# A change to a kernel

A Trainium2 kernel in raw Bass. Each change is traced through the code before it is run; then its result is given, and at the end why.

## The inputs

The reference program's inputs, by name, type and shape:

~~~text
x: float32 [3125, 128]
src: int32 [103125]
dst: int32 [103125]
edge_attr_32: float32 [103125, 32]
edge_attr_64: float32 [103125, 64]
edge_weight: float32 [103125]
L0_gnn_weight: float32 [128, 128]
L0_gnn_bias: float32 [128]
L1_gnn_rad_w0: float32 [64, 256]
L1_gnn_rad_b0: float32 [256]
L1_gnn_rad_w1: float32 [256, 128]
L1_gnn_rad_b1: float32 [128]
L1_gnn_sph_w0: float32 [32, 256]
L1_gnn_sph_b0: float32 [256]
L1_gnn_sph_w1: float32 [256, 128]
L1_gnn_sph_b1: float32 [128]
L1_gnn_wq: float32 [128, 128]
L1_gnn_wk: float32 [128, 128]
L1_gnn_wv: float32 [128, 128]
~~~

## The kernel

This version passes the check below. Parts that the changes do not touch are left out, as marked.

~~~python
from contextlib import ExitStack
import concourse.bass as bass
from concourse import mybir
P = 128
WIN = 42
PARTS = 3
DIGITS = 64
TILES = 4
GE = P * TILES
HEADS, HD = 8, 16
RAD, SPH, HID = 64, 32, 256
EPS = 1e-5
# ... lines 13 to 17 left out
CHUNK = 4
LO = P
NARROW = 8
WIDE = 144
SPAN = 4
# ... lines 23 to 31 left out
class Step:
    def __init__(self, c, unroll=1, i=0, p=0, total=0):
        self.c, self.unroll, self.i, self.p, self.total = c, unroll, i, p, total
    @property
    def n(self):
        return self.i * self.unroll + self.c
    @property
    def tick(self):
        return self.p * self.total + self.n
    def before(self, k):
        return isinstance(self.n, int) and self.n < k
    def is_last(self, k=1):
        return isinstance(self.n, int) and self.n >= self.total - k
    def sub(self, r, j, total):
        return Step(self.c * r + j, self.unroll * r, self.i, self.p, total)
    def span(self, total):
        return Step((self.c + 1) // SPAN, max(1, self.unroll // SPAN), self.i, self.p, total)
    def slot(self, k):
        return self.c % k
    def round(self, k):
        per_pass = (self.total - self.slot(k) + k - 1) // k
        return self.p * per_pass + self.turn(k)
    def turn(self, k):
        return self.i * (self.unroll // k) + self.c // k
    def __add__(self, d):
        return Step(self.c + d, self.unroll, self.i, self.p, self.total)
    def __sub__(self, d):
        return self + (-d)
class MlpSemaphores:
    def __init__(self, sem, sems, w, ring):
# ... lines 62 to 67 left out
        self.s_w = sem(f"s_w_{w}")
        self.s_seed = sem(f"s_seed_{w}")
def run_steps(eng, total, step, p=0, unroll=UNROLL, last=LAST):
    turns = (total - FIRST - last) // unroll
    assert FIRST + turns * unroll + last == total and turns > 0
    for c in range(FIRST):
        step(Step(c, p=p, total=total))
    with eng.Fori(0, turns) as i:
        for j in range(unroll):
            step(Step(FIRST + j, unroll, i, p, total))
    for c in range(total - last, total):
        step(Step(c, p=p, total=total))
def at(eng, value):
# ... lines 81 to 83 left out
def build(nc, x, x_pad, src_idx, src_e, dst_e, dst_row, dst_first, cut_e, rad_t, sph_t, w_l0, b_l0, rad_w0, rad_b0,
          rad_w1, rad_b1, sph_w0, sph_b0, sph_w1, sph_b1, wq, wk, wv, out):
    N, D = x.shape
    NB = x_pad.shape[1]
    NP = NB * P
    G = dst_row.shape[0]
    COLS = G * TILES
    WINDOWS1, WINDOWS2 = NP // NARROW, -(-NP // WIN)
    QROWS = PARTS * WIN
    PAIRS = G // 2
    UNITS = (PAIRS + 1) // 2
    SPANS = (UNITS + 1) // SPAN
    COLS1 = UNITS * 2 * TILES
    DENSE = COLS - COLS1
    KEYS = NB * NARROW
    LEN, LEN1 = SPAN * 2 * TILES, FIRST * 2 * TILES
# ... lines 100 to 106 left out
    HI = NP // DIGITS
    with ExitStack() as ctx:
        def sb(name, shape, dt=F32):
            return ctx.enter_context(nc.sbuf_tensor(name, shape, dt))
        def sem(name):
            return ctx.enter_context(nc.semaphore(name))
# ... lines 113 to 117 left out
        w_d = nc.dram_tensor("w_d", (PAIRS * P, TILES * D), F32).ap()
        q_d = nc.dram_tensor("q_d", (NP + WIN, PARTS, D), BF16).ap()
        acc = sb("acc", [P, NP + WIDE])
        nodes = sb("nodes", [P, NB, D])
        arena = sb("arena", [P, RING2 * TILES * 2 * D])
        count = sb("count", [P, 2 * NB * WIDE])
        late = sb("late", [P, 3 * 2 * GE + GE])
        idx = sb("idx", [P, 4, 2 * TILES], I32)
        onehot = sb("onehot", [P, 2, 2 * TILES, WIN])
# ... lines 127 to 136 left out
        relrow0 = sb("relrow0", [PAIRS, 2, GE])
        relrow = sb("relrow", [PAIRS, 2, GE], BF16)
        base_f = sb("base_f", [P, PAIRS])
        base_i = sb("base_i", [1, PAIRS], I32)
# ... lines 141 to 146 left out
        span_f = sb("span_f", [1, SPANS])
        span_i = sb("span_i", [1, SPANS], I32)
# ... lines 149 to 155 left out
        iota_win = sb("iota_win", [P, WIN])
        iota_part = sb("iota_part", [P, 1])
        iota_row = sb("iota_row", [1, WIN, PARTS])
# ... lines 159 to 182 left out
        def part(tile, at, n):
            return tile[:, at:at + n], at + n
        def part_bf(tile, at, n):
            return tile[:, at:at + n // 2].bitcast(BF16), at + n // 2
        def part_i(tile, at, n):
            return tile[:, at:at + n].bitcast(I32), at + n
        prod, to = part(late, 0, 2 * TILES * D)
        prod = prod.rearrange("p (k f) -> p k f", k=2)
        msg, to = part(late, to, 2 * TILES * D)
        msg = msg.rearrange("p (k t f) -> p k t f", k=2, t=TILES)
# ... lines 193 to 201 left out
        dst_rowi = dst_rowi[0:PAIRS, :].rearrange("p (k e) -> p k e", k=2)
        base_bi, to = part_i(late, to, PAIRS)
        gath1, to = part(arena, 0, 4 * TILES * D)
        gath1 = gath1.rearrange("p (k f) -> p k f", k=4)
        xs_sb, to = part(arena, to, NB * D)
        xs_sb = xs_sb.rearrange("p (b f) -> p b f", b=NB)
        check, to = part(arena, to, COLS + 2 * DENSE)
        src_i, to = part_i(arena, to, COLS)
        dig_i, _ = part_i(arena, 0, 2 * COLS)
        dig_i = dig_i.rearrange("p (k e) -> p k e", k=2)
        hi_hot, to = part_bf(arena, 0, 4 * HI * DEG_COLS)
        hi_hot = hi_hot.rearrange("p (k t a) -> p k t a", k=4, t=DEG_COLS)
        lo_hot, to = part_bf(arena, 4 * TILES * D, 4 * DIGITS * DEG_COLS)
        lo_hot = lo_hot.rearrange("p (k t a) -> p k t a", k=4, t=DEG_COLS)
        dig, to = part_bf(acc, 0, 4 * DEG_STEPS * DEG_COLS)
        dig = dig.rearrange("p (j c k) -> p j c k", j=2, k=2)
        gath2 = arena[:, :].rearrange("p (k f) -> p k f", k=RING2)
        counts = count[:, :].rearrange("p (k h w) -> p k h w", k=2, h=NB)
        x_t, to = part(count, 0, 2 * CHUNK * P)
        x_t = x_t.rearrange("p (k f) -> p k f", k=2)
        q_rest, to = part(count, to, CHUNK * D)
        q_parts, to = part_bf(count, to, 4 * 3 * CHUNK * D)
        q_parts = q_parts.rearrange("p (k t f) -> p k t f", k=4, t=3)
        x_raw = hid[:, :, :, :].rearrange("p a b c -> p (a b c)")[:, 0:NB * D].rearrange("p (b f) -> p b f", b=NB)
        kv_out = arena[:, 0:4 * CHUNK * 2 * D].rearrange("p (c b f) -> p c b f", c=4, b=CHUNK)
        def blocks(c):
            return range(CHUNK * c, min(NB, CHUNK * (c + 1)))
        bank = [ctx.enter_context(nc.psum_tensor(f"bank{i}", [P, 512], F32)) for i in range(8)]
# ... lines 230 to 239 stand in the diff
        s_const = sem("s_const")
        s_part = sem("s_part")
        s_whi = sem("s_whi")
        s_pre = sem("s_pre")
        s_set = sem("s_set")
        s_viol = sem("s_viol")
        s_hot = sem("s_hot")
        s_degmm = sem("s_degmm")
        s_degp = sem("s_degp")
        s_xsa = sem("s_xsa")
        s_xs = sem("s_xs")
        s_b1 = sem("s_b1")
        s_bias = sem("s_bias")
        s_biasc = sem("s_biasc")
        s_pass1 = sem("s_pass1")
        s_fill = sem("s_fill")
        s_batch = sem("s_batch")
        s_count = sem("s_count")
        s_add = sem("s_add")
        s_span = sem("s_span")
        s_wide = sem("s_wide")
        s_zero = sem("s_zero")
        s_tile = sem("s_tile")
        s_idx1 = sems("s_idx1_", 4)
        s_gath1 = sems("s_gath1_", 4)
        s_hot1 = sem("s_hot1")
        s_sum1 = sem("s_sum1")
        s_acc1 = sem("s_acc1")
# ... lines 268 to 297 left out
        mlp1, mlp2 = MlpSemaphores(sem, sems, 1, 2), MlpSemaphores(sem, sems, 2, 3)
# ... lines 299 to 307 left out
        s_msg = sem("s_msg")
        s_sum2 = sem("s_sum2")
        s_acc2 = sem("s_acc2")
# ... lines 311 to 330 left out
        def groups2(s):
            return [s.sub(4, j, G) for j in range(4) if not s.is_last() or j < 2]
        def pairs2(s):
            return [s.sub(2, j, PAIRS) for j in range(2) if not s.is_last() or j < 1]
        def mlps2(s):
            return [s.sub(3, j, MLPS2) for j in range(3) if not s.is_last() or j < 1]
        @block.sync
        def _(sp):
# ... lines 339 to 350 left out
            def load_features(m, mlp, group):
                edge, k = at(sp, group.n * GE), m.slot(mlp.ring)
                if not m.before(mlp.ring):
                    sp.wait_ge(mlp.s_lo, (m - mlp.ring).tick + 1)
                sp.dma_start(xraw[:, k, 0, :], rad_t[:, ds(edge, GE)]).then_inc(mlp.s_x[k], 16)
                for j in range(2):
                    sp.dma_start(xraw[j * SPH:(j + 1) * SPH, k, 1, :], sph_t[:, ds(edge, GE)]).then_inc(mlp.s_x[k], 16)
            def load_idx(pair, s_idx, s_gath, ring):
                first = at(sp, pair.n * 2)
                if not pair.before(4):
                    for j in range(2):
                        old = (pair - 4).sub(2, j, 2 * pair.total)
                        sp.wait_ge(s_gath[old.slot(ring)], (old.turn(ring) + 1) * 16 * TILES)
                sp.dma_start(idx[:, pair.slot(4), :].rearrange("p (j t) -> p j t", j=2),
                             src_idx[:, ds(first, 2), :]).then_inc(s_idx[pair.slot(4)], 16)
            def store_weights(s):
                row = at(sp, s.n * P)
# ... lines 368 to 370 left out
            def sweep1(s):
                load_idx(s, s_idx1, s_gath1, 4)
                load_features(s, mlp1, s.sub(4, 0, G))
                if not s.before(3):
                    store_weights(s - 3)
                if s.is_last():
# ... lines 377 to 379 left out
            with sp.Fori(0, n_pass1) as p:
                steps1(sp, sweep1, p)
                sp.wait_ge(s_acc1, p * UNITS + UNITS)
# ... lines 383 to 388 left out
            for c in range(CHUNKS):
                n, rows = len(blocks(c)), slice(blocks(c)[0] * P, (blocks(c)[-1] + 1) * P)
                sp.wait_ge(s_projc, blocks(c)[-1] // 2 + 1)
                sp.dma_start(kv_d[rows, :].rearrange("(b p) f -> p b f", p=P),
                             kv_out[:, c % 4, 0:n, :]).then_inc(s_kvt[c % 4], 16)
                sp.wait_ge(s_lo, c + 1)
                for part in range(PARTS):
                    sp.dma_start(q_d[rows, part, :].rearrange("(b p) f -> p b f", p=P),
                                 q_parts[:, c % 4, part, 0:n * D].rearrange("p (b f) -> p b f", f=D)
                                 ).then_inc(s_qt[c % 4], 16)
                    if c == 1:
                        sp.dma_start(q_d[NP:NP + WIN, part, :],
                                     q_parts[0:WIN, 1, part, 0:D]).then_inc(s_qt[1], 16)
            def load_rows(pair):
                a, h = pair.slot(2), slice(2 * pair.slot(2), 2 * pair.slot(2) + 2)
                first = at(sp, pair.n * 2)
                if not pair.before(2):
                    sp.wait_ge(s_hott, (pair - 2).tick * 2 + 2)
                sp.dma_start(relrow_sb[:, h, :],
                             relrow_d[ds(first, 2), :].partition_broadcast(P)).then_inc(s_rr[a], 16)
                base = sp.value_load(base_i[0:1, ds(pair.n, 1)], min_val=0, max_val=NP - 1)
                if not pair.before(2):
                    sp.wait_ge(s_q, (pair - 2).tick * 2 + 2)
                first = at(sp, base * PARTS)
                sp.dma_start(qwin[0:QROWS, a, :],
                             q_d.rearrange("n t f -> (n t) f")[ds(first, QROWS), :]).then_inc(s_qw[a], 16)
            def load_weights(s):
                row = at(sp, s.n * P)
                if not s.before(2):
                    sp.wait_ge(s_qkw, (s - 2).sub(4, 0, G).tick + 1)
                sp.dma_start(w_sb[:, s.slot(2), :], w_d[ds(row, P), :]).then_inc(s_wload[s.slot(2)], 16)
            def sweep2(s):
                mlps, first = mlps2(s), s.sub(4, 0, G)
                if s.before(1):
                    for pair in pairs2(s):
                        load_idx(pair, s_idx2, s_gath2, RING2)
                    for j, m in enumerate(mlps):
                        load_features(m, mlp2, first + j + 1)
# ... lines 427 to 435 left out
                for j, pair in enumerate(pairs2(s)):
                    load_idx(pair, s_idx2, s_gath2, RING2)
                    load_rows(pair)
                    if j == 0:
                        load_features(mlps[0], mlp2, first + 1)
                        load_weights(s)
                        if not s.is_last():
                            load_features(mlps[1], mlp2, first + 2)
                    else:
                        load_features(mlps[2], mlp2, first + 3)
            with sp.Fori(0, n_pass2) as p:
                steps2(sp, sweep2, p)
                sp.wait_ge(s_acc2, p * PAIRS + PAIRS)
# ... lines 449 to 461 left out
        def _(pool):
            pool.iota(check[:, 0:KEYS], [[1, KEYS]], base=0, channel_multiplier=0,
# ... lines 464 to 467 left out
            pool.iota(iota_win[:, :], [[1, WIN]], base=0, channel_multiplier=0,
                      allow_small_or_imprecise_dtypes=True).then_inc(s_const, 1)
            pool.iota(iota_row[:, :, :], [[PARTS, WIN], [0, PARTS]], base=0, channel_multiplier=0,
# ... lines 471 to 476 left out
            pool.affine_select(out=ident[:, :], in_=ident[:, :], compare_op=ALU.not_equal, fill=1.0, base=0,
# ... lines 478 to 491 left out
            step(pool.tensor_tensor(rel[:, :].rearrange("p (g t) -> p g t", t=2 * TILES),
                                    dst_f[:, :].rearrange("p (g t) -> p g t", t=2 * TILES),
                                    base_f[:, :].unsqueeze(2).to_broadcast([P, PAIRS, 2 * TILES]), ALU.subtract))
# ... lines 495 to 511 left out
            assert 2 + whole == SPANS
            step_wait(v)
            step(pool.tensor_copy(check[:, 0:COLS], rel[:, :]))
            step(pool.tensor_scalar(check[:, COLS:COLS + DENSE], near[:, :], (WIN - 0.4) / NARROW, None, ALU.mult))
            v = step(pool.tensor_scalar(check[:, COLS + DENSE:COLS + 2 * DENSE], coff[:, :],
                                        (WIN - 0.4) / (WIDE - NARROW + 1), None, ALU.mult))
# ... lines 518 to 555 left out
            def sweep1(s):
                pool.wait_ge(s_idx1[s.slot(4)], s.round(4) * 16 + 16)
                for j in range(2):
                    if not s.before(2):
                        pool.wait_ge(s_sum1, (s - 2).tick + 1)
                    gather(s, j, s_idx1, s_gath1, gath1, xs_d, D)
            def sweep2(s):
                for pair in pairs2(s):
                    pool.wait_ge(s_idx2[pair.slot(4)], pair.round(4) * 16 + 16)
                    for j in range(2):
                        group = pair.sub(2, j, G)
                        if not group.before(RING2):
                            pool.wait_ge(s_msg, (group - RING2).tick + 1)
# ... lines 569 to 574 left out
            with pool.Fori(0, n_pass1) as p:
                steps1(pool, sweep1, p)
                pool.wait_ge(s_acc1, p * UNITS + UNITS)
                start_over(s_gath1, 2 * UNITS, s_again[0])
# ... lines 579 to 582 left out
            with pool.Fori(0, n_pass2) as p:
                steps2(pool, sweep2, p)
                pool.wait_ge(s_acc2, p * PAIRS + PAIRS)
                start_over(s_gath2, G, s_again[1])
        @block.scalar
        def _(act):
# ... lines 589 to 625 left out
            act.activation(b1_full[:, :], bank[4][:, 0:D], ACT.Copy).then_inc(s_biasc, 1)
            act.wait_ge(s_biasc, 1)
            def seed_bias(w_ps, mlp):
                act.activation(w_ps.rearrange("p (t f) -> p t f", t=TILES),
                               b1_full[:, :].unsqueeze(1).to_broadcast([P, TILES, D]), ACT.Copy).then_inc(mlp.s_seed, 1)
            def split_hi(s, mlp):
                k = s.slot(mlp.ring)
                act.wait_ge(mlp.s_x[k], (s.round(mlp.ring) + 1) * 48)
                if not s.before(2):
                    act.wait_ge(mlp.s_l1, ((s - 2).tick + 1) * 4)
                act.activation(xsplit[0:RAD, s.slot(2), :, :], xraw[:, k, :, :], ACT.Copy).then_inc(mlp.s_hi, 1)
            def silu(s, mlp):
                hid_ps = hid1_ps if mlp is mlp1 else hid2_ps
                for c in range(4):
                    act.wait_ge(mlp.s_l1, s.tick * 4 + c + 1)
                    if c == 0 and not s.before(2):
                        act.wait_ge(mlp.s_w, (s - 2).tick + 1)
                    act.activation(hid[:, s.slot(2), c, :], hid_ps[s.sub(4, c, 4 * s.total).slot(len(hid_ps))][:, :], ACT.Silu,
                                   bias=b0[:, c:c + 1]).then_inc(mlp.s_silu, 1)
            def activate(s, mlp):
                if s.before(1):
                    split_hi(s, mlp)
                    split_hi(s + 1, mlp)
                    silu(s, mlp)
                if not s.is_last(2):
                    split_hi(s + 2, mlp)
                if not s.is_last():
                    silu(s + 1, mlp)
            def sweep1(s):
                activate(s, mlp1)
                act.wait_ge(mlp1.s_w, s.tick + 1)
                if not s.before(2):
                    act.wait_ge(s_wstore[s.slot(2)], ((s - 2).round(2) + 1) * 16)
                act.activation(w_sb[:, s.slot(2), :], w1_ps[0][:, :], ACT.Copy).then_inc(s_wcopy, 1)
                if not s.is_last():
                    act.wait_ge(s_wcopy, s.tick + 1)
                    seed_bias(w1_ps[0][:, :], mlp1)
                if s.c % SPAN == SPAN - 1:
                    clear_counts(s.span(SPANS) - 1)
                if s.is_last():
                    clear_counts(s.span(SPANS))
# ... lines 667 to 670 left out
            with act.Fori(0, n_pass1) as p:
# ... lines 672 to 674 left out
                act.wait_ge(s_acc1, p * UNITS + UNITS)
# ... lines 676 to 684 left out
            def copy_transposes(c):
# ... lines 686 to 689 left out
                act.activation(x_t[:, c % 2, cols], bank[2 + c % 2][:, cols], ACT.Copy).then_inc(s_trc, 1)
            def q_hi(c):
# ... lines 692 to 695 left out
                act.activation(q_parts[:, c % 4, 0, cols], bank[4 + c % 2][:, cols], ACT.Copy).then_inc(s_hi, 1)
# ... lines 697 to 700 left out
            def copy_kv(c):
                if c >= 4:
                    act.wait_ge(s_kvt[c % 4], c // 4 * 16)
                for b in blocks(c)[::2]:
                    n = min(2, NB - b)
                    act.wait_ge(s_proj, b + n)
                    act.activation(kv_out[:, c % 4, b % CHUNK:b % CHUNK + n, :].rearrange("p b f -> p (b f)"),
                                   bank[6 + b // 2 % 2][:, 0:n * 2 * D], ACT.Copy).then_inc(s_projc, 1)
# ... lines 709 to 723 left out
            def sweep2(s):
                first = s.sub(4, 0, G)
                for j, m in enumerate(mlps2(s)):
                    activate(m, mlp2)
                    if not m.before(1) and not m.is_last():
                        group = first + (j or -1)
                        act.wait_ge(s_qkw, group.tick + 1)
                        seed_bias(w2_ps[(m - 1).slot(2)][:, :], mlp2)
            with act.Fori(0, n_pass2) as p:
                steps2(act, sweep2, p)
                act.wait_ge(s_acc2, p * PAIRS + PAIRS)
# ... lines 735 to 741 left out
        def _(pe):
            def count_src(s):
                b = s.slot(4)
                pe.wait_ge(s_hot, s.n + 1)
                for t in range(DEG_COLS):
                    half = t % 2 * DIGITS
                    mm = pe.matmul(bank[1][half:half + DIGITS, 0:HI], lo_hot[:, b, t, :], hi_hot[:, b, t, :],
                                   start=(isinstance(s.n, int) and s.n == 0 and t < 2),
                                   stop=(isinstance(s.n, int) and s.n == DEG_STEPS - 1 and t >= DEG_COLS - 2),
                                   skip_group_check=True)
                mm.then_inc(s_degmm, 1)
# ... lines 753 to 755 left out
            pe.matmul(bank[0][:, 0:1], ones[:, :], small[:, 2:3], start=True, stop=True).then_inc(s_viol, 1)
            for c in range(DEG_LOOP, DEG_STEPS):
                count_src(Step(c, total=DEG_STEPS))
            pe.wait_ge(s_pre, PRE.passes)
            n_pass1, n_pass2 = passes(pe, 1), passes(pe, 2)
            pe.wait_ge(s_wts, WEIGHTS)
            pe.wait_ge(s_set, SET.all)
            pe.wait_ge(s_whi, 2)
            pe.wait_ge(s_b1, 16)
            pe.matmul(bank[4][:, :], ones_bf[:, :], b1_bf[:, :], start=True, stop=True).then_inc(s_bias, 1)
            pe.wait_ge(s_biasc, 1)
            def layer1(s, mlp, chunks=range(4)):
                b, hid_ps = s.slot(2), hid1_ps if mlp is mlp1 else hid2_ps
                k = len(hid_ps)
                if 0 in chunks:
                    pe.wait_ge(mlp.s_lo, s.tick + 1)
                for c in chunks:
                    if not s.before(1) or c >= k:
                        pe.wait_ge(mlp.s_silu, s.tick * 4 + c + 1 - k)
                    to = hid_ps[s.sub(4, c, 4 * s.total).slot(k)][:, :]
                    m, cols = c // 2, slice((c % 2) * P, (c % 2) * P + P)
                    mm = pe.matmul(to, w0_hi[:, m, cols], xsplit[:, b, m, :], start=True, stop=(m == 1))
# ... lines 778 to 784 stand in the diff
                    if s.before(seeded):
                        pe.matmul(w_ps[:, :], ones_bf[:, :], b1_bf[:, :], start=True, stop=False, skip_group_check=True)
                    else:
                        earlier = Step(s.c - seeded, s.unroll, s.i, s.p, s.total - seeded)
                        pe.wait_ge(mlp.s_seed, earlier.tick + 1)
                for c in chunks:
                    pe.wait_ge(mlp.s_silu, s.tick * 4 + c + 1)
# ... lines 792 to 820 stand in the diff
                if not batch.before(2):
                    pe.wait_ge(s_add, (batch - 2).tick * 2 + 2)
                for t in range(2):
                    mm = pe.matmul(count_ps[j % 2][:, t * KEYS:(t + 1) * KEYS], low_hot[:, 2 * j + t, :],
                                   key_hot[:, 2 * j + t, :], start=True, stop=True, skip_group_check=True)
                mm.then_inc(s_count, 1)
            def sum_span(k, tiles):
                pe.wait_ge(s_add, tiles)
                for h in range(NB):
                    mm = pe.matmul(span_ps, xs_sb[:, h, :], counts[:, k.slot(2), h, :], start=(h == 0),
                                   stop=(h == NB - 1), skip_group_check=True)
                mm.then_inc(s_span, 1)
            def sweep1(s):
                dense = not s.is_last()
                if s.before(1):
                    layer1(s, mlp1)
                else:
                    pe.wait_ge(s_wcopy, s.tick)
                if not dense:
                    pe.wait_ge(s_acc1, s.tick)
                    sum_span(s.span(SPANS), (s.p + 1) * DENSE)
                if dense:
                    count_batch(s, 0)
                    layer1(s + 1, mlp1)
                    count_batch(s, 1)
# ... lines 846 to 856 stand in the diff
                pe.wait_ge(s_acc1, p * UNITS + UNITS)
                pe.wait_ge(s_again[0], p + 1)
                pe.wait_ge(s_wide, p * SPANS + SPANS)
                pe.wait_ge(s_wcopy, p * UNITS + UNITS)
            def convolve(c):
                if c >= 2:
                    pe.wait_ge(s_row, blocks(c - 2)[-1] + 1)
                for b in blocks(c):
                    at = b % CHUNK * D
                    mm = pe.matmul(bank[c % 2][:, at:at + D], acc[:, b * P:(b + 1) * P], w_l0_sb[:, :],
                                   start=True, stop=True, skip_group_check=True)
                mm.then_inc(s_conv, 1)
            def transpose(c):
                if c >= 2:
                    pe.wait_ge(s_trc, c - 1)
                for b in blocks(c):
                    pe.wait_ge(s_norm, b + 1)
                    at = b % CHUNK * P
                    mm = pe.transpose(bank[2 + c % 2][:, at:at + P], nodes[:, b, :], ident[:, :])
                mm.then_inc(s_tr, 1)
            def project(c):
                pe.wait_ge(s_trc, c + 1)
                if c >= 2:
                    pe.wait_ge(s_rest, c - 1)
                for b in blocks(c):
                    at = b % CHUNK * P
                    mm = pe.matmul(bank[4 + c % 2][:, at:at + D], x_t[:, c % 2, at:at + P], wqkv[:, 0:D],
                                   start=True, stop=True, skip_group_check=True)
                mm.then_inc(s_projq, 1)
                for b in blocks(c):
                    if b >= 4 and b % 2 == 0:
                        pe.wait_ge(s_projc, b // 2 - 1)
                    at, to = b % CHUNK * P, b % 2 * 2 * D
                    pe.matmul(bank[6 + b // 2 % 2][:, to:to + 2 * D], x_t[:, c % 2, at:at + P], wqkv[:, D:3 * D],
                              start=True, stop=True, skip_group_check=True).then_inc(s_proj, 1)
            convolve(0)
            convolve(1)
            for c in range(CHUNKS):
                if c + 2 < CHUNKS:
                    convolve(c + 2)
                transpose(c)
                if c >= 1:
                    project(c - 1)
            project(CHUNKS - 1)
            pe.wait_ge(s_projc, (NB + 1) // 2)
            def expand_q(g):
                pair, j = Step(g.c // 2, max(1, g.unroll // 2), g.i, g.p, PAIRS), g.slot(2)
                pe.wait_ge(s_hott, g.tick + 1)
                if j == 0:
                    pe.wait_ge(s_qw[pair.slot(2)], (pair.round(2) + 1) * 16)
                if not g.before(2):
                    pe.wait_ge(s_qk, (g - 2).tick + 1)
                for t in range(TILES):
                    to, edges = q_ps[j][:, t * D:(t + 1) * D], slice(t * P, (t + 1) * P)
# ... lines 911 to 957 stand in the diff
            for c in range(CHUNKS):
                if c >= 2:
                    pe.wait_ge(s_frow, c - 1)
                for b in blocks(c):
                    at = b % CHUNK * P
                    mm = pe.transpose(bank[c % 2][:, at:at + P], acc[:, b * P:(b + 1) * P], ident[:, :])
                mm.then_inc(s_ftr, 1)
        @block.vector
        def _(dve):
            done = [0]
            def pre(ins):
                done[0] += 1
                ins.then_inc(s_pre, 1)
                return done[0]
            def pre_wait(v):
                dve.wait_ge(s_pre, v)
            def pair_bcast(row):
                return row.unsqueeze(2).to_broadcast([P, PAIRS, 2 * TILES])
            def by_pair(t):
                return t.rearrange("p (g t) -> p g t", t=2 * TILES)
            dve.wait_ge(s_const, 3)
            dve.wait_ge(s_src, 16)
# ... lines 980 to 987 left out
            def hots(s):
                b = s.slot(4)
                if not s.before(4):
# ... lines 991 to 1003 left out
            v = pre(dve.tensor_scalar(small[:, 0:1], small[:, 0:1], WIN - 0.5, None, ALU.is_gt))
# ... lines 1005 to 1008 left out
            for c in range(DEG_LOOP, DEG_LOOP + 4):
                hots(Step(c, total=DEG_STEPS))
            dve.wait_ge(s_viol, 1)
            v = pre(dve.tensor_scalar(small[:, 3:4], bank[0][:, 0:1], 0.5, None, ALU.is_lt))
# ... lines 1013 to 1018 left out
            for c in range(DEG_LOOP + 4, DEG_STEPS):
                hots(Step(c, total=DEG_STEPS))
            dve.wait_ge(s_degmm, DEG_STEPS)
            for own, half in ((deg, 0), (deg_odd, DIGITS)):
                by_half = bank[1][half:half + DIGITS, 0:HI].rearrange("p (b h) -> p h b", h=2)
# ... lines 1024 to 1046 left out
            v_rb = pre(dve.tensor_scalar(small[0:PAIRS, 4:5], relrow0[:, 0, 0:1], small[0:PAIRS, 3:4], None, ALU.mult))
            pre(dve.tensor_scalar(span_f[:, :], span_f[:, :], small[0:1, 3:4], None, ALU.mult))
            pre(dve.tensor_scalar(coff_i[:, :], coff[0:1, :], small[0:1, 3:4], None, ALU.mult))
            pre(dve.tensor_scalar(small[:, 5:6], small[:, 3:4], float(WIN - NARROW), float(NARROW), ALU.mult, ALU.add))
# ... lines 1051 to 1054 left out
            pre(dve.tensor_scalar(relrow0[:, :, :], relrow0[:, :, :], small[0:PAIRS, 4:5], None, ALU.subtract))
# ... lines 1056 to 1079 left out
            def start_pass2(p):
                dve.tensor_scalar(relrow[:, :, :], relrow0[:, :, :], off[0:PAIRS, 0:1], float(PARTS),
# ... lines 1082 to 1085 left out
                dve.tensor_scalar(off[:, :], off[:, :], float(WIN), None, ALU.add).then_inc(s_pass2, 1)
                dve.wait_ge(s_pass2, p * 4 + 4)
            def one_hot(s):
                at = rel[:, ds(s.n * 2 * TILES, 2 * TILES)].unsqueeze(2).to_broadcast([P, 2 * TILES, WIN])
                nodes_in = iota_win[:, :].unsqueeze(1).to_broadcast([P, 2 * TILES, WIN])
                return dve.tensor_tensor(onehot[:, s.slot(2), :, :], at, nodes_in, ALU.is_equal)
            def split_lo(s, mlp):
                dve.wait_ge(mlp.s_hi, s.tick + 1)
                dve.tensor_tensor(xsplit[RAD:P, s.slot(2), :, :], xraw[:, s.slot(mlp.ring), :, :],
                                  xsplit[0:RAD, s.slot(2), :, :].bitcast(F32), ALU.subtract).then_inc(mlp.s_lo, 1)
            def load(row, first, n, most):
                _, values = nc.values_load_multi_w_load_instructions(
                    row[0:1, ds(first, n)], engines=[mybir.EngineType.DVE], min_val=0, max_val=most,
                    skip_runtime_bounds_check_because="the rows hold node numbers and offsets checked against the width")
                return values
            def add_window(base, width, ps, s_sum, value, s_acc, tick):
                dve.wait_ge(s_sum, value)
                here = acc[:, ds(base, width)]
                dve.tensor_tensor(here, here, ps, ALU.add).then_inc(s_acc, 1)
# ... lines 1105 to 1110 left out
            def add_counts(s, j, t, offset):
                tile, span = s.sub(2 * TILES, 2 * j + t, DENSE), s.span(SPANS)
                if t == 0:
                    dve.wait_ge(s_count, s.sub(BATCHES, j, BATCHES * (UNITS - 1)).tick + 1)
                if not tile.before(1):
                    dve.wait_ge(s_add, tile.tick)
                if j == 0 and t == 0 and s.c % SPAN == SPAN - 1 and not span.before(2):
                    dve.wait_ge(s_zero, (span - 2).tick + 1)
                here = counts[:, span.slot(2), :, ds(offset, NARROW)]
                dve.tensor_tensor(here, here, count_ps[j % 2][:, t * KEYS:(t + 1) * KEYS].rearrange("p (h w) -> p h w", h=NB),
                                  ALU.add).then_inc(s_add, 1)
            def sweep1(s):
                dense, more = not s.is_last(), not s.is_last(2)
                closing = s.c % SPAN == SPAN - 1
                if s.before(1):
                    one_hot(s).then_inc(s_hot1, 1)
                    split_lo(s, mlp1)
                    split_lo(s + 1, mlp1)
                    for j in range(BATCHES):
                        hots(s, j)
                bases = load(base_i, s.n, 1, NP - 1)
                offsets = load(coff_i, s.n * 2 * TILES, 2 * TILES, WIDE - NARROW) if dense else None
                def batch(j):
                    for t in range(2 if dense else 0):
# ... lines 1135 to 1139 left out
                if more:
                    split_lo(s + 2, mlp1)
                if closing:
                    add_span(s.span(SPANS) - 1, load(span_i, (s.span(SPANS) - 1).n, 1, NP - 1)[0])
                batch(2)
                if dense:
                    if not s.before(1):
                        dve.wait_ge(s_sum1, s.tick)
                    one_hot(s + 1).then_inc(s_hot1, 1)
                if s.is_last():
                    base = load(span_i, s.span(SPANS).n, 1, NP - 1)[0]
                    dve.wait_ge(s_acc1, s.tick)
                    add_span(s.span(SPANS), base)
                    dve.wait_ge(s_wide, s.span(SPANS).tick + 1)
                if closing:
                    dve.wait_ge(s_wide, s.span(SPANS).tick)
                if not s.before(1):
                    dve.wait_ge(s_acc1, s.tick)
                add_window(bases[0], WIN, sum1_ps, s_sum1, s.tick + 1, s_acc1, s.tick)
                batch(3)
            def add_span(k, base):
                add_window(base, WIDE, span_ps, s_span, k.tick + 1, s_wide, k.tick)
            dve.wait_ge(s_fill, 2)
            with dve.Fori(0, n_pass1) as p:
                start_pass1(p)
                steps1(dve, sweep1, p)
                dve.wait_ge(s_wide, p * SPANS + SPANS)
                dve.wait_ge(s_zero, p * SPANS + SPANS)
# ... lines 1168 to 1186 left out
            def layer0_row(b):
                if b % CHUNK == 0:
                    dve.wait_ge(s_conv, b // CHUNK + 1)
                at = b % CHUNK * D
                dve.scalar_tensor_tensor(out=nodes[:, b, :], in0=bank[b // CHUNK % 2][:, at:at + D],
# ... lines 1192 to 1199 left out
            def split_q(c):
# ... lines 1201 to 1204 left out
                dve.tensor_tensor(q_rest[:, cols], bank[4 + c % 2][:, cols], q_parts[:, c % 4, 0, cols],
# ... lines 1206 to 1222 left out
            def pair_of(g):
                return Step(g.c // 2, max(1, g.unroll // 2), g.i, g.p, PAIRS)
            def kv(g):
                return gath2[:, g.slot(RING2), :].rearrange("p (t c f) -> p t c f", t=TILES, c=2)
            def one_hot_t(g):
# ... lines 1228 to 1230 left out
                if not g.before(2):
# ... lines 1232 to 1234 left out
            def times_k(g):
                j = g.slot(2)
                dve.wait_ge(s_gath2[g.slot(RING2)], (g.turn(RING2) + 1) * 16 * TILES)
                dve.wait_ge(s_q, g.tick + 1)
                if not g.before(2):
# ... lines 1240 to 1242 left out
            def times_w(g, s=None, m=None):
# ... lines 1244 to 1248 left out
                else:
                    dve.wait_ge(mlp2.s_w, m.tick + 1)
                    w = w2_ps[m.slot(2)][:, :]
                dve.tensor_tensor(prod[:, j, :], prod[:, j, :], w, ALU.mult).then_inc(s_qkw, 1)
            def head_sums(g):
                j = g.slot(2)
                dve.wait_ge(s_qkw, g.tick + 1)
                dve.tensor_reduce(red[:, j, :, :].rearrange("p t h -> p (t h)"),
                                  prod[:, j, :].rearrange("p (h d) -> p h d", d=HD), AX.X, ALU.add).then_inc(s_red, 1)
            def times_cutoff(g):
                j = g.slot(2)
                weight = cut[:, ds(g.n * TILES, TILES)].unsqueeze(2).to_broadcast([P, TILES, HEADS])
                dve.wait_ge(s_red, g.tick + 1)
                dve.tensor_tensor(alpha[:, j, :, :], red[:, j, :, :], weight, ALU.mult).then_inc(s_al, 1)
            def message(g):
                j = g.slot(2)
                a = alpha[:, j, :, :].unsqueeze(3).to_broadcast([P, TILES, HEADS, HD])
                dve.wait_ge(s_al, g.tick + 1)
                if not g.before(2):
                    dve.wait_ge(s_sum2, (g - 2).tick + 1)
                dve.tensor_tensor(msg[:, j, :, :].rearrange("p t (h d) -> p t h d", d=HD),
                                  kv(g)[:, :, 1, :].rearrange("p t (h d) -> p t h d", d=HD), a,
                                  ALU.mult).then_inc(s_msg, 1)
# ... lines 1272 to 1278 stand in the diff
                if s.before(1):
                    split_lo(m[0], mlp2)
                    one_hot(pairs[0])
                    one_hot_t(g)
                    one_hot_t(g + 1)
                    times_k(g)
                    split_lo(m[1], mlp2)
                    one_hot_t(g + 2)
                    bases = load(base_i, 0, 1, NP - 1)
                else:
                    bases = load(base_i, s.n * 2 - 1, 2, NP - 1)
                    times_w(g - 1, m=m[0] - 1)
                times_w(g, s=s)
                if not s.before(1):
                    head_sums(g - 1)
                if not last:
                    split_lo(m[2], mlp2)
                if not s.before(1):
                    times_cutoff(g - 1)
                times_k(g + 1)
                if not s.before(1):
                    message(g - 1)
                head_sums(g)
                if not last:
                    one_hot_t(g + 3)
                times_cutoff(g)
                message(g)
                times_w(g + 1, m=m[0])
# ... lines 1307 to 1318 stand in the diff
                split_lo(m[2] + 1, mlp2)
                one_hot_t(g + 4)
# ... lines 1321 to 1330 stand in the diff
                one_hot(pairs[1] + 1)
                times_k(g + 4)
            pre_wait(v_off)
            dve.wait_ge(s_clear, 1)
            dve.wait_ge(s_part, 16)
            with dve.Fori(0, n_pass2) as p:
                start_pass2(p)
                steps2(dve, sweep2, p)
                dve.wait_ge(s_acc2, p * PAIRS + PAIRS)
                dve.wait_ge(s_again[1], p + 1)
            def layer1_row(b):
                if b % CHUNK == 0:
                    c = b // CHUNK
                    rows = nodes[:, b:blocks(c)[-1] + 1, :].rearrange("p b f -> p (b f)")
                    dve.wait_ge(s_ftr, c + 1)
                    dve.tensor_tensor(rows, rows, bank[c % 2][:, 0:len(blocks(c)) * D], ALU.add).then_inc(s_frow, 1)
            for c in range(CHUNKS):
                statistics(c, layer1_row, s_frow, lambda b: b // CHUNK + 1, s_fbn, s_fmv)
                variance(c, s_fmv, s_fvar)
                if c >= 1:
                    scale_and_shift(c - 1, s_fstd, s_finv, s_fshift)
            scale_and_shift(CHUNKS - 1, s_fstd, s_finv, s_fshift)
# ... lines 1353 to 1407 left out
~~~

## The check

Each version is built for the chip and then run in the instruction-level simulator with its race detector on. The run must end, and the outputs must be finite and agree with the reference within bounds. A version can fail by a data race, a semaphore race, a deadlock, NaN or inf, wrong values, a read of memory that it has not written, or a refusal by the build. The simulator fills memory that was never written with NaN and refuses most reads of bytes that still belong to an earlier tile.

## Change 1, to the kernel above

~~~diff
--- before.py
+++ after.py
@@ -230,10 +230,10 @@
         hid1_ps, hid2_ps = bank[0:4], bank[0:3]
         w1_ps, w2_ps = bank[4:5], bank[3:5]
         count_ps = bank[5:7]
-        sum1_ps = bank[7][:, 2 * WIN:3 * WIN]
-        span_ps = bank[7][:, 5 * WIN:5 * WIN + WIDE]
+        sum1_ps = bank[7][:, 0:WIN]
+        span_ps = bank[7][:, WIN:WIN + WIDE]
         q_ps = bank[5:7]
-        sum2_ps = bank[7][:, 2 * WIN:3 * WIN]
+        sum2_ps = bank[7][:, 0:2 * WIN].rearrange("p (k n) -> p k n", k=2)
         s_dst = sem("s_dst")
         s_src = sem("s_src")
         s_wts = sem("s_wts")
@@ -778,7 +778,7 @@
                     if m == 0:
                         mm = pe.matmul(to, w0_lo[:, m, cols], xsplit[:, b, m, :], start=False, stop=True)
                     mm.then_inc(mlp.s_l1, 1)
-            def layer2(s, mlp, w_ps, chunks=range(4)):
+            def layer2(s, mlp, w_ps, chunks=range(4), sums=None):
                 b = s.slot(2)
                 seeded = 1 if mlp is mlp1 else 2
                 if 0 in chunks:
@@ -792,29 +792,26 @@
                     for t in range(TILES):
                         mm = pe.matmul(w_ps[:, t * D:(t + 1) * D], hid[:, b, c, t * P:(t + 1) * P], w1[:, c, :],
                                        start=False, stop=(c == 3), skip_group_check=True)
-                if 3 in chunks:
-                    mm.then_inc(mlp.s_w, 1)
-            def add_tile(rows, b, k):
-                first = k if k + 2 < 2 * TILES else k - 2
-                at = 2 * WIN - (k - first) * WIN
-                return pe.matmul(bank[7][:, at:at + 3 * WIN], rows,
-                                 onehot[:, b, first:first + 3, :].rearrange("p t n -> p (t n)"), start=(k == 0),
-                                 stop=(k == 2 * TILES - 1), skip_group_check=True)
-            def sum1(s):
-                b = s.slot(2)
-                pe.wait_ge(s_hot1, s.tick + 1)
-                if not s.before(1):
-                    pe.wait_ge(s_acc1, s.tick)
-                if s.c % SPAN == SPAN - 1:
-                    pe.wait_ge(s_wide, (s.span(SPANS) - 1).tick + 1)
-                if s.is_last():
-                    pe.wait_ge(s_wide, s.span(SPANS).tick + 1)
-                for j in range(2):
-                    k = 2 * b + j
-                    pe.wait_ge(s_gath1[k], (s.turn(2) + 1) * 16 * TILES)
-                    for t in range(TILES):
-                        mm = add_tile(gath1[:, k, t * D:(t + 1) * D], b, j * TILES + t)
-                mm.then_inc(s_sum1, 1)
+                        if c == 3 and t == TILES - 1:
+                            mm.then_inc(mlp.s_w, 1)
+                        if sums and t % 2 == 1:
+                            sums(2 * c + t // 2)
+            def sum1_tile(s, k):
+                b, j, t = s.slot(2), k // TILES, k % TILES
+                if k == 0:
+                    pe.wait_ge(s_hot1, s.tick + 1)
+                    if not s.before(1):
+                        pe.wait_ge(s_acc1, s.tick)
+                    if s.c % SPAN == SPAN - 1:
+                        pe.wait_ge(s_wide, (s.span(SPANS) - 1).tick + 1)
+                    if s.is_last():
+                        pe.wait_ge(s_wide, s.span(SPANS).tick + 1)
+                if t == 0:
+                    pe.wait_ge(s_gath1[2 * b + j], (s.turn(2) + 1) * 16 * TILES)
+                mm = pe.matmul(sum1_ps, gath1[:, 2 * b + j, t * D:(t + 1) * D], onehot[:, b, k, :], start=(k == 0),
+                               stop=(k == 2 * TILES - 1), skip_group_check=True)
+                if k == 2 * TILES - 1:
+                    mm.then_inc(s_sum1, 1)
             def count_batch(s, j):
                 batch = s.sub(BATCHES, j, BATCHES * (UNITS - 1))
                 pe.wait_ge(s_batch, batch.tick + 1)
@@ -846,11 +843,9 @@
                 if s.c % SPAN == SPAN - 1:
                     pe.wait_ge(s_acc1, s.tick)
                     sum_span(s.span(SPANS) - 1, s.sub(2 * TILES, 0, DENSE).tick)
-                layer2(s, mlp1, w1_ps[0])
+                layer2(s, mlp1, w1_ps[0], sums=lambda k: sum1_tile(s, k))
                 if dense:
                     count_batch(s, 2)
-                sum1(s)
-                if dense:
                     count_batch(s, 3)
             with pe.Fori(0, n_pass1) as p:
                 steps1(pe, sweep1, p)
@@ -911,47 +906,58 @@
                     mm = pe.matmul(to, onehot_t[0:QROWS, j, edges], qwin[0:QROWS, pair.slot(2), :], start=True, stop=True,
                                    skip_group_check=True)
                 mm.then_inc(s_q, 1)
+            def sum2_tile(g, t):
+                pair, j = Step(g.c // 2, max(1, g.unroll // 2), g.i, g.p, PAIRS), g.slot(2)
+                if t == 0:
+                    pe.wait_ge(s_msg, g.tick + 1)
+                    if j == 0 and not pair.before(2):
+                        pe.wait_ge(s_acc2, pair.tick - 1)
+                mm = pe.matmul(sum2_ps[:, pair.slot(2), :], msg[:, j, t, :], onehot[:, pair.slot(2), j * TILES + t, :],
+                               start=(j == 0 and t == 0), stop=(j == 1 and t == TILES - 1), skip_group_check=True)
+                if t == TILES - 1:
+                    mm.then_inc(s_sum2, 1)
             def sum2(g):
-                pair, j = Step(g.c // 2, max(1, g.unroll // 2), g.i, g.p, PAIRS), g.slot(2)
-                pe.wait_ge(s_msg, g.tick + 1)
-                if j == 0 and not pair.before(1):
-                    pe.wait_ge(s_acc2, pair.tick)
                 for t in range(TILES):
-                    mm = add_tile(msg[:, j, t, :], pair.slot(2), j * TILES + t)
-                mm.then_inc(s_sum2, 1)
-            def mlp_group(m, group):
+                    sum2_tile(g, t)
+            def mlp_group(m, group, sums):
                 if not m.is_last():
                     layer1(m + 1, mlp2, range(3))
                 w_ps = w2_ps[m.slot(2)]
                 if not m.before(2):
                     pe.wait_ge(s_qkw, (group - (2 if m.slot(3) == 2 else 3)).tick + 1)
-                layer2(m, mlp2, w_ps, range(1))
+                layer2(m, mlp2, w_ps, range(1), sums)
                 if not m.is_last():
                     layer1(m + 1, mlp2, range(3, 4))
-                layer2(m, mlp2, w_ps, range(1, 4))
+                layer2(m, mlp2, w_ps, range(1, 4), sums)
             def sweep2(s):
                 mlps, first = mlps2(s), s.sub(4, 0, G)
                 if s.before(1):
                     layer1(mlps[0], mlp2)
                     expand_q(first)
                     expand_q(first + 1)
-                mlp_group(mlps[0], first + 1)
+                def two_before(k):
+                    if not s.before(1) and k < TILES:
+                        sum2_tile(first - 2, k)
+                def before_and_first(k):
+                    if k >= TILES:
+                        sum2_tile(first, k - TILES)
+                    elif not s.before(1):
+                        sum2_tile(first - 1, k)
+                def second(k):
+                    if k < TILES:
+                        sum2_tile(first + 1, k)
+                mlp_group(mlps[0], first + 1, two_before)
                 if s.is_last():
                     sum2(first - 1)
                     sum2(first)
                     sum2(first + 1)
                     return
                 expand_q(first + 2)
-                if not s.before(1):
-                    sum2(first - 1)
-                mlp_group(mlps[1], first + 2)
+                mlp_group(mlps[1], first + 2, before_and_first)
                 expand_q(first + 3)
-                sum2(first)
-                sum2(first + 1)
-                mlp_group(mlps[2], first + 3)
+                mlp_group(mlps[2], first + 3, second)
                 expand_q(first + 4)
                 expand_q(first + 5)
-                sum2(first + 2)
             with pe.Fori(0, n_pass2) as p:
                 steps2(pe, sweep2, p)
                 pe.wait_ge(s_acc2, p * PAIRS + PAIRS)
@@ -1272,7 +1278,7 @@
             def add_pair(pair, base):
                 if not pair.before(1):
                     dve.wait_ge(s_acc2, pair.tick)
-                add_window(base, WIN, sum2_ps, s_sum2, pair.tick * 2 + 2, s_acc2, pair.tick)
+                add_window(base, WIN, sum2_ps[:, pair.slot(2), :], s_sum2, pair.tick * 2 + 2, s_acc2, pair.tick)
             def sweep2(s):
                 g, m, pairs = s.sub(4, 0, G), mlps2(s), pairs2(s)
                 last = s.is_last()
@@ -1307,12 +1313,12 @@
                 if not last:
                     times_k(g + 2)
                 head_sums(g + 1)
+                times_cutoff(g + 1)
+                message(g + 1)
                 if not s.before(1):
                     add_pair(pairs[0] - 1, bases[0])
-                times_cutoff(g + 1)
                 if not last:
                     one_hot(pairs[1])
-                message(g + 1)
                 if last:
                     add_pair(pairs[0], bases[1])
                     return
@@ -1321,10 +1327,10 @@
                 times_w(g + 2, m=m[1])
                 times_k(g + 3)
                 head_sums(g + 2)
-                add_pair(pairs[0], bases[-1])
                 times_cutoff(g + 2)
                 one_hot_t(g + 5)
                 message(g + 2)
+                add_pair(pairs[0], bases[-1])
                 if not s.is_last(2):
                     split_lo(m[2] + 2, mlp2)
                     one_hot_t(g + 6)
~~~

### Trace

1. Hunks in order.
 - PSUM views: `sum1_ps` becomes `bank[7][:, 0:WIN]` (columns 0-41), `span_ps` columns 42-185, and `sum2_ps` columns 0-83 as two slots of 42.
 - `layer2` gains `sums`, a callback after every second matmul. `s_w` is incremented at c == 3, t == 3.
 - `add_tile` and `sum1` go. `sum1_tile(s, k)` writes `sum1_ps` with 42-column matmuls.
 - PE `sweep1` passes the lambda to `layer2`, so the sums run before `count_batch(s, 2)`.
 - `sum2_tile` writes slot `pair.slot(2)`, and its wait becomes `s_acc2 >= pair.tick - 1`.
 - `mlp_group` and PE `sweep2` spread the four sums over the three MLP groups.
 - DVE `add_pair` reads the pair's slot, and `message(g + 1)` and `message(g + 2)` now precede their `add_pair`.

2. Shapes and space. Bank 7 holds 512 fp32 columns. The highest column used is 185, so each output stays in one bank. In `sum1_tile` the stationary operand is a [128, 128] slice of `gath1` and the moving one is `onehot[:, b, k, :]` [128, 42], giving [128, 42], equal to `sum1_ps`. `sum2_tile` has the same shape. The TensorE writes PSUM and the DVE reads one PSUM input; both are legal.

3. Was `add_tile` needed to cover or initialise columns? Its three-tile output put tile k at column 84 and the neighbours around it. Now every tile goes straight to the same 42 columns, k = 0 with start=True and k = 1..7 accumulating. All 42 columns are written at k = 0, so no unwritten read arises, and the sum is the intended one.

4. Callback counts. k = 2*c + t//2 at t = 1, 3 gives 0,1 | 2,3 | 4,5 | 6,7. Pass 1 makes each of its 8 tiles once. In pass 2 `range(1)` gives 0,1 and `range(1, 4)` gives 2..7, again 0..7. At c = 3, t = 3, `s_w` is attached before `sums(7)`, so it lands on the layer2 matmul.

5. Do interleaved groups clear each other's written bits? A start=True matmul clears the bits of its whole bank on the quadrants written. In pass 1, `sum_span` finishes issuing before `layer2`, and only sum1 tiles touch bank 7 inside it; layer2 writes bank 4. In pass 2 the PE order is sum2(first-2) in mlps[0], sum2(first-1) then sum2(first) in mlps[1], and sum2(first+1) in mlps[2]. With first = 4 that is groups 2,3 (pair 1), then 4,5 (pair 2). Pair 2 starts after pair 1's last matmul on the same in-order queue. The clear removes bits, not data, so slot 1's finished sum survives.

6. Pass 1 waits. The old `sum1` waited for `s_hot1`, `s_acc1`, two `s_wide` values and `s_gath1`; all reappear, at k == 0 or t == 0. Could the earlier position deadlock? At a closing step, tile 0 waits for `s_wide` from DVE `add_span`, which is issued before `batch(2)`, hence before the DVE needs `count_batch(s, 2)`. `sum_span` is issued before `layer2`. For s > 0, tile 0 needs `s_acc1 >= s.tick`, incremented by step s-1's `add_window` after its `batch(2)`. PE issued that count in step s-1. `one_hot(s + 1)` is also in the previous DVE step. Bank 7 remains exclusive between the DVE readers and the PE in pass 1.

7. Pass 2 progress. sum2(first) inside mlps[1] needs `message(g)`, which precedes `times_w(g + 1, m=m[0])` and uses stored weights through `times_w(g, s=s)`, so mlps[1] does not wait for itself. sum2(first+1) in mlps[2] needs `message(g + 1)`, which needs m[0]'s weights and `times_k(g + 2)`; `expand_q(first + 2)` precedes mlps[1]. `message(g + 1)` waits for sum2(g-1), placed in mlps[1]. DVE `add_pair(pairs[0])` waits for sum2(g+1) in mlps[2]; the `split_lo(m[2] + 1)` that PE's `layer1` there needs is issued earlier. Some waits in `one_hot_t` and `times_k` are left out, but no printed cycle exists.

8. One-hot reuse. `one_hot(pairs[1])` overwrites slot 1, last used by pair 2s-1, after `add_pair(pairs[0] - 1)` waited for `s_sum2`. `one_hot(pairs[1] + 1)` likewise follows `add_pair(pairs[0], ...)`. These close.

9. Does the new sum2 wait keep PE and DVE apart in bank 7? Before: `if j == 0 and not pair.before(1): pe.wait_ge(s_acc2, pair.tick)`, so pair n started only after pair n-1 was read. Now: `not pair.before(2)` and `pair.tick - 1`. Pair 1 has no such wait; pair 2 waits for 1, meaning only pair 0 was added; pair 10 waits for 9, leaving pair 9's read open.

10. Could the `s_msg` wait order them instead? Take pair 1. Its first group is g = 2; PE waits `s_msg >= 3`. On the DVE, sweep 0 now runs `message(g + 2)` and afterwards `add_pair(pairs[0], bases[-1])`, so `s_msg` reaches 3 before pair 0 is read. PE in sweep 1 can then write columns 42-83 while the DVE reads columns 0-41. For pair 2, groups 4 and 5: DVE sweep 1 issues `message(g)` and `message(g + 1)`, both before `add_pair(pairs[0] - 1, ...)`, which reads pair 1. PE writes pair 2 after `s_msg >= 5` and `s_acc2 >= 1`; neither includes that read. The other PE waits around sum2(first), among them `s_silu`, `s_seed` and `s_qkw` for first-1, point at work before that read as well.

11. Do disjoint columns suffice? The bytes differ, but both slots lie in bank 7 and all four quadrants. The Trainium skill's PSUM page says two different engines on one bank × quadrant at once raise a collision even at disjoint columns, and that guarding must be by bank, not address. The hardware does not arbitrate. The pass 1 code agrees in practice: `sum1_tile` waits for `s_wide` although `span_ps` has other columns. Pass 2 dropped that protection.

12. Same slot across pairs n and n-2 is ordered by `pair.tick - 1`. `msg` reuse is guarded by `s_sum2`. The last sweep emits first-2 through the callback and first-1, first, first+1 afterwards, so every group is summed once.

13. Weighing: arithmetic, bits, slots and progress hold. The unordered PE write against the DVE read of bank 7 recurs for every successive pair of windows, first at pair 1 against pair 0. The forecast is that the race check reports this PSUM bank conflict; the remaining doubt is whether it compares banks or only bytes.

Verdict before the run: it fails with a data race (chance of passing: 14 in 100).

### Result

The version failed with a data race.

~~~text
PsumBankConflict: PSUM bank conflict (core 0): DVE READ(bank7) and the earlier PE WRITE(bank7) both use PSUM bank 7, partitions 0-31, and nothing orders them: the earlier instruction is PE instruction #3331 and engine DVE is only synchronized with PE instructions through #3322.
Prior Instruction I-8951 :  PE Matmult out=[dt.float32@bank7_set:[[512, 128], [1, 42]]] in=[dt.float32@onehot_set+84:[[672, 128], [1, 42]], dt.float32@late_set+1280:[[3584, 128], [1, 128]]] start_tensor_calc=False stop_tensor_calc=False tile_size=(128, 128) tile_position=(0, 0) 
Current Instruction I-15170 : DVE TensorTensor out=[dt.float32@acc_set:R[DVE_tmp_15173][[3344, 128], [1, 42]]] in=[dt.float32@acc_set:R[DVE_tmp_15173][[3344, 128], [1, 42]], dt.float32@bank7_set+42:[[512, 128], [1, 42]]] op=AluOpType.add  update:S[s_acc2]++1
~~~

## Trying a fix

Steps 9 to 11 found it: DVE I-15170 reads `bank7_set+42`, slot 1, beside PE #3331 writing slot 0, with DVE synchronized only through #3322. All eight banks are taken in pass 2, so `sum2_tile` must again wait for the previous pair's `s_acc2`.

~~~diff
--- before.py
+++ after.py
@@ -911,6 +911,6 @@
                 if t == 0:
                     pe.wait_ge(s_msg, g.tick + 1)
-                    if j == 0 and not pair.before(2):
-                        pe.wait_ge(s_acc2, pair.tick - 1)
+                    if j == 0 and not pair.before(1):
+                        pe.wait_ge(s_acc2, pair.tick)
                 mm = pe.matmul(sum2_ps[:, pair.slot(2), :], msg[:, j, t, :], onehot[:, pair.slot(2), j * TILES + t, :],
                                start=(j == 0 and t == 0), stop=(j == 1 and t == TILES - 1), skip_group_check=True)
~~~

Each pair's first matmul now follows the DVE read of the previous pair, so bank 7 has one user at a time. The new risk is deadlock: in `mlps[1]` the PE waits for `add_pair(pairs[0] - 1)`, which needs `sum2(first - 1)`, already issued, and `message(g + 1)`, whose weights and `expand_q(first + 2)` precede it. The odd pairs close likewise. Left-out waits leave a small doubt. Chance of passing: 88 in 100.

The patched version passed the check.

The run confirms that the restored wait removes the reported conflict without a deadlock or wrong values; the patched version was not run on a chip. It cures the fault. It gives up the overlap that the second slot was meant to allow, so a pair's first matmul again waits for the previous add, while the interleaved sums stay.

## Why change 1 failed

The rule, from the message and the Trainium skill's PSUM page, is that two engines need ordering per bank and quadrant, even at disjoint columns. Before the change, `not pair.before(1)` with `pair.tick` supplied it; `s_msg` cannot, because both even-pair messages precede the odd pair's add. By that page a chip would be harmed when the accesses overlap: a collision error and wrong data read. That is not run.

The trace in hindsight. The forecast was right, and the result settles that the checker compares banks, not only bytes.

Step 10 is false in "PE in sweep 1 can then write columns 42-83 while the DVE reads columns 0-41". Before those tiles, `mlp_group(mlps[0], ...)` runs `layer1(m + 1, mlp2, range(3))` with m = 3, waiting for `s_lo` >= 5. DVE issues that increment, `split_lo(m[2] + 2, mlp2)` with m[2] = 2, after pair 0's add.

Step 13 repeats it: "recurs for every successive pair of windows, first at pair 1 against pair 0". The printed lines first leave pair 2 against pair 1 open, which is step 10's other case.

To carry over. When a PSUM accumulator is split into two slots and its wait is loosened by one turn, check whether both slots share a bank and quadrant. If they do, TensorE's write to one still needs ordering against VectorE's read of the other, so also trace which indirect waits order each parity.
